# A change to a kernel

A Trainium2 kernel in raw Bass. Each change is traced through the code before it is run; then its result is given, and at the end why.

## The inputs

From the reference program:

~~~python
kernel_name = 'mk_adj_preln_d2_adj_r2_e70964'
_drawn_inputs = setup_inputs
def setup_inputs(seed: int=0):
    np.random.seed(seed)
    _w = jnp.asarray
    def _rec_inputs():
        import jax
        import jax.numpy as jnp
        _gk = jax.random.key(seed)
        x = -0.0005207 + 1.001 * jax.random.normal(jax.random.fold_in(_gk, 1), (4096, 128), jnp.float32)
        _a = jax.random.bernoulli(jax.random.fold_in(_gk, 2), 0.00195312, (4096, 4096))
        _a = jnp.logical_or(_a, jnp.swapaxes(_a, -1, -2))
        _a = jnp.logical_or(_a, jnp.eye(4096, dtype=bool))
        _af = _a.astype(jnp.float32)
        _af = _af * jax.random.uniform(jax.random.fold_in(_gk, 3), (4096, 4096), jnp.float32, 0.05, 2.05)
        adj = _af
        return (x, adj)
    x, adj = _rec_inputs()
    def _L0_gnn_setup():
        import jax, jax.numpy as jnp
        import numpy as np
        N = 4096
        D = 128
        CUTOFF = 1.0
        MU = 1.0
        SIGMA = 0.5
        def sensitivity(r, mu, sigma):
            return jnp.exp(-(1.0 / r - 1.0 / mu) ** 2 / (2.0 * sigma * sigma))
        key = jax.random.key(seed)
        k_z, k_d, k_w = jax.random.split(key, 3)
        z = jax.random.normal(k_z, (N, D), dtype=jnp.float32)
        dist_matrix = jax.random.uniform(k_d, (N, N), dtype=jnp.float32) * 2.0 + 0.05
        W = jax.random.normal(k_w, (D, D), dtype=jnp.float32)
        B = jnp.zeros((D,), dtype=jnp.float32)
        return {'z': z, 'dist_matrix': dist_matrix, 'W': W, 'B': B}
    _L0_gnn_all = _L0_gnn_setup()
    _L0_gnn_in = {k: v for k, v in _L0_gnn_all.items() if k in ('W', 'B')}
    del _L0_gnn_all
    def _L1_gnn_setup():
        import jax, jax.numpy as jnp
        import numpy as np
        N = 4096
        D_IN = 128
        D_OUT = 128
        key = jax.random.key(seed)
        k1, k2, k3 = jax.random.split(key, 3)
        x = jax.random.normal(k1, (N, D_IN), dtype=jnp.float32)
        adj = jax.random.uniform(k2, (N, N), dtype=jnp.float32)
        W = jax.random.normal(k3, (D_OUT, D_IN), dtype=jnp.float32) * (1.0 / np.sqrt(D_IN))
        return {'x': x, 'adj': adj, 'W': W}
    _L1_gnn_all = _L1_gnn_setup()
    _L1_gnn_in = {k: v for k, v in _L1_gnn_all.items() if k in ('W',)}
    del _L1_gnn_all
    return {'x': x, 'adj': adj, 'L0_gnn_W': _L0_gnn_in['W'], 'L0_gnn_B': _L0_gnn_in['B'], 'L1_gnn_W': _L1_gnn_in['W']}
def setup_inputs(seed=0):
    import zlib
    import numpy as np
    out = dict(_drawn_inputs(seed))
    spreads = {'L0_gnn_B': (0.0, 0.435)}
    factors = {}
    for name, (base, spread) in spreads.items():
        noise = np.random.default_rng([zlib.crc32(name.encode()), seed]).standard_normal(out[name].shape)
        drawn = base * np.exp(spread * noise) if base else spread * noise
        out[name] = jnp.asarray(drawn.astype(out[name].dtype))
    for name, factor in factors.items():
        out[name] = (out[name] * factor).astype(out[name].dtype)
    return out
~~~

## The kernel

This version passes the check below.

~~~python
from contextlib import ExitStack
import concourse.bass as bass
from concourse import mybir
P = 128
F32 = mybir.dt.float32
ALU = mybir.AluOpType
ACT = mybir.ActivationFunctionType
AX_X = mybir.AxisListType.X
EPS = 1e-5
CUTOFF = 1.0
LN_GUARD = 2.0 ** -30
G = 8
ORDER = [0, 1, 3, 4, 7, 2, 5, 6]
PHASES = [(0, 1, 0), (1, 2, 0), (3, 3, 3), (6, 2, 6)]
LATE = {
    0: [],
    3: [(3, 0, 0, True, False, 0), (4, 0, 1, False, False, 0), (5, 0, 2, False, True, 0)],
    6: [(1, 0, 3, True, False, 0), (2, 0, 4, False, True, 0), (3, 1, 3, True, False, 0), (4, 1, 4, False, True, 0),
        (5, 2, 3, True, False, 0), (5, 2, 4, False, True, 0), (6, 0, 5, True, True, 0), (7, 1, 5, True, True, 1),
        (7, 2, 5, True, True, 0)],
}
SHARE = {0: 0, 3: 1, 6: 3}
ADDS = {
    0: [],
    3: [(6, 0, 0), (7, "once", None)],
    6: [(3, 0, 0), (5, 1, 0), (6, 2, 0), (7, 0, 0), (G, "once", None), (G, 1, 1), (G, 2, 0)],
}
LATE_SLOTS = 3
RAW, KEPT, WTS = 4, 4, 4
AHEAD = 3
MUL_LAG = 3
def stored(known, slot=None):
    return [int(c >= known and slot in (None, p % KEPT)) for p, c in enumerate(ORDER)]
def at_once(known):
    return [int(c < known) for c in ORDER]
def per_step(items, known):
    return [sum(min(i[0], G - 1) == p for i in items[known]) for p in range(G)]
class Turn:
    def __init__(self, first, w, known):
        self.first, self.w, self.known = first, w, known
        self.row = first + w
    def blocks(self, p, per=1):
        return (self.first * G + p) * per + self.w * (G * per)
    def tally(self, events, p=0):
        before = sum(sum(events(k)) * n for f, n, k in PHASES if f < self.first)
        return before + self.w * sum(events(self.known)) + sum(events(self.known)[:p])
def build(nc, x, adj, w0, b0, w1, out):
    N, D = x.shape
    ROWS = N // G
    T = ROWS // P
    NT = N // P
    NB = G * G
    ctx = ExitStack()
    with ctx:
        def sb(name, shape):
            return ctx.enter_context(nc.sbuf_tensor(name, shape, F32))
        def ps(name, shape):
            return ctx.enter_context(nc.psum_tensor(name, shape, F32))
        def sem(name):
            return ctx.enter_context(nc.semaphore(name))
        spill = nc.dram_tensor("adj_t_spill", [G, G + 1, P, T, ROWS], F32, kind="Internal").ap()
        ident = sb("ident", [P, P])
        ones_row = sb("ones_row", [1, P])
        w0_sb = sb("w0_sb", [D, D])
        w1_sb = sb("w1_sb", [D, D])
        w1t = sb("w1t", [D, D])
        b_row = sb("b_row", [1, D])
        b_all = sb("b_all", [P, D])
        x1 = sb("x1", [P, NT, D])
        msg = sb("msg", [P, NT, D])
        support = sb("support", [P, NT, D])
        mixed = sb("mixed", [D, G, ROWS])
        raw = sb("raw", [P, RAW, T, ROWS])
        kept = sb("kept", [P, KEPT, T, ROWS])
        late = sb("late", [P, LATE_SLOTS, T, ROWS])
        wt = sb("wt", [P, WTS, T, ROWS])
        x1t = sb("x1t", [D, ROWS])
        x1_now = sb("x1_now", [P, T, D])
        hid = sb("hid", [P, T, D])
        hid_t = sb("hid_t", [D, ROWS])
        bn = sb("bn", [P, NT, 6])
        mv = sb("mv", [P, NT, 2])
        var0 = sb("var0", [P, NT])
        rs0 = sb("rs0", [P, NT])
        tmp0 = sb("tmp0", [P, NT])
        rowpart = sb("rowpart", [P, T, G])
        pows = sb("pows", [P, 2, T])
        inv = sb("inv", [P, 2, T])
        tmp1 = sb("tmp1", [P, 2, T])
        scale = sb("scale", [P, T])
        dinv = sb("dinv", [P, NT])
        mix_end = sb("mix_end", [D, 2, ROWS])
        fin = sb("fin", [P, 2, T, D])
        turned_ps = ps("turned_ps", [P, T, ROWS])
        acc0 = ps("acc0", [D, ROWS])
        acc_once = ps("acc_once", [D, ROWS])
        acc_late = ps("acc_late", [D, ROWS])
        side = ps("side", [P, ROWS])
        x_loaded = sem("x_loaded")
        w_loaded = sem("w_loaded")
        raw_loaded = [sem(f"raw_loaded{i}") for i in range(RAW)]
        spilled = [sem(f"spilled{i}") for i in range(KEPT)]
        late_loaded = [sem(f"late_loaded{i}") for i in range(LATE_SLOTS)]
        out_written = [sem(f"out_written{i}") for i in range(2)]
        ident_zeroed = sem("ident_zeroed")
        ident_done = sem("ident_done")
        turned = sem("turned")
        copied = sem("copied")
        summed = sem("summed")
        cut_done = sem("cut_done")
        ln_done = sem("ln_done")
        inv_done = sem("inv_done")
        quad_done = sem("quad_done")
        wt_done = sem("wt_done")
        acc0_done = sem("acc0_done")
        once_done = sem("once_done")
        late_done = sem("late_done")
        added = sem("added")
        x1_kept = sem("x1_kept")
        rows_summed = sem("rows_summed")
        x1t_copied = sem("x1t_copied")
        x1_turned = sem("x1_turned")
        x1_done = sem("x1_done")
        stats_done = sem("stats_done")
        moments_done = sem("moments_done")
        pows_done = sem("pows_done")
        pows_ln = sem("pows_ln")
        pows_exp = sem("pows_exp")
        newton = sem("newton")
        dinv_done = sem("dinv_done")
        scale_done = sem("scale_done")
        hid_done = sem("hid_done")
        hid_turned = sem("hid_turned")
        hid_t_done = sem("hid_t_done")
        sup_multiplied = sem("sup_multiplied")
        sup_done = sem("sup_done")
        small_mm = sem("small_mm")
        small_copied = sem("small_copied")
        bn_all = sem("bn_all")
        mv_all = sem("mv_all")
        var_all = sem("var_all")
        ln_all = sem("ln_all")
        exp_all = sem("exp_all")
        newton_all = sem("newton_all")
        h0_done = sem("h0_done")
        h0_turned = sem("h0_turned")
        h0_t_done = sem("h0_t_done")
        m_multiplied = sem("m_multiplied")
        msg_done = sem("msg_done")
        end_mixed = sem("end_mixed")
        end_added = sem("end_added")
        mix_turned = sem("mix_turned")
        out_summed = sem("out_summed")
        out_relu = sem("out_relu")
        out_done = sem("out_done")
        adj_blocks = adj.rearrange("(g a p) (c j) -> g c p a j", a=T, p=P, j=ROWS)
        x_rows = x.rearrange("(t p) d -> p t d", p=P)
        out_rows = out.rearrange("(g a p) d -> g p a d", a=T, p=P)
        NUM_ADDS = sum(n * len(ADDS[k]) for _, n, k in PHASES)
        NUM_LATE = sum(n * len(LATE[k]) for _, n, k in PHASES)
        LAST_KNOWN = PHASES[-1][2]
        END = [(r, c) for rows in (range(T), range(T, G)) for c in range(LAST_KNOWN, G) for r in rows]
        def turns(eng, turn, phases):
            for first, n, known in phases:
                if n == 1:
                    turn(Turn(first, 0, known))
                else:
                    with eng.Fori(0, n) as w:
                        turn(Turn(first, w, known))
        block = ctx.enter_context(nc.Block())
        @block.sync
        def _(sp):
            def load(t, p, n):
                if n >= RAW:
                    sp.wait_ge(cut_done, t.blocks(p - RAW + 1))
                sp.dma_start(raw[:, p % RAW], adj_blocks[t.row + p // G, ORDER[p % G]]).then_inc(raw_loaded[p % RAW], 16)
            def store(t, p):
                sp.wait_ge(copied, t.blocks(p + 1, 2))
                sp.dma_start(spill[t.row, 1 + ORDER[p]], kept[:, p % KEPT]).then_inc(spilled[p % KEPT], 16)
            def load_late(t, j):
                _, r, c, _, _, _ = LATE[t.known][j]
                jobs = t.tally(lambda k: per_step(LATE, k)) + j
                freed = jobs - LATE_SLOTS + 2 if j >= LATE_SLOTS else t.tally(lambda k: per_step(LATE, k)) + 1
                sp.wait_ge(late_done, freed)
                sp.dma_start(late[:, j % LATE_SLOTS], spill[t.w * SHARE[t.known] + r, 1 + c]).then_inc(late_loaded[j % LATE_SLOTS], 16)
            def wait_spilled(first):
                for slot in range(KEPT):
                    sp.wait_ge(spilled[slot], 16 * sum(n * sum(stored(k, slot)) for f, n, k in PHASES if f < first))
            def turn(t, last=False):
                jobs = LATE[t.known]
                for p in range(G):
                    if not (last and p + AHEAD >= G):
                        load(t, p + AHEAD, t.first * G + p + AHEAD)
                    if stored(t.known)[p]:
                        store(t, p)
                    for j, job in enumerate(jobs):
                        if job[0] == p + 1:
                            load_late(t, j)
            sp.dma_start(x1[:, 0:NT // 2], x_rows[:, 0:NT // 2]).then_inc(x_loaded, 16)
            sp.dma_start(x1[:, NT // 2:NT], x_rows[:, NT // 2:NT]).then_inc(x_loaded, 16)
            first = Turn(0, 0, 0)
            load(first, 0, 0)
            sp.dma_start(w0_sb[:], w0).then_inc(w_loaded, 16)
            sp.dma_start(w1_sb[:], w1).then_inc(w_loaded, 16)
            sp.dma_start(b_row[:], b0.rearrange("(a d) -> a d", a=1)).then_inc(w_loaded, 16)
            for n in range(1, AHEAD):
                load(first, n, n)
            for phase in PHASES[:-1]:
                wait_spilled(phase[0])
                turns(sp, turn, [phase])
            f, n, known = PHASES[-1]
            wait_spilled(f)
            turn(Turn(f, 0, known))
            turn(Turn(f, 1, known), last=True)
            wait_spilled(G)
            for j, (r, c) in enumerate(END):
                sp.wait_ge(late_done, NUM_LATE + j - LATE_SLOTS + 2)
                slot = (NUM_LATE + j) % LATE_SLOTS
                sp.dma_start(late[:, slot], spill[r, 1 + c]).then_inc(late_loaded[slot], 16)
            for r in range(G):
                sp.wait_ge(out_done, r + 1)
                sp.dma_start(out_rows[r], fin[:, r % 2]).then_inc(out_written[r % 2], 16)
            for b in range(2):
                sp.wait_ge(out_written[b], 16 * (G // 2))
        @block.gpsimd
        def _(pool):
            nc.gpsimd.memset(ident[:], 0.0).then_inc(ident_zeroed, 1)
            nc.gpsimd.memset(ones_row[:], 1.0).then_inc(x1_kept, 1)
            pool.wait_ge(ident_zeroed, 1)
            nc.gpsimd.affine_select(out=ident[:], in_=ident[:], compare_op=ALU.not_equal, fill=1.0, base=0,
                                    pattern=[[-1, P]], channel_multiplier=1).then_inc(ident_done, 1)
            nc.gpsimd.memset(mixed[:, 0:G // 2], 0.0).then_inc(once_done, 1)
            nc.gpsimd.memset(mixed[:, G // 2:G - 1], 0.0).then_inc(late_done, 1)
            nc.gpsimd.memset(mixed[:, G - 1:G], 0.0).then_inc(added, 1)
            with pool.Fori(0, G) as g:
                pool.wait_ge(x1_done, g + 1)
                nc.gpsimd.tensor_copy(x1[:, bass.ds(g * T, T), :], x1_now[:]).then_inc(x1_kept, 1)
        @block.tensor
        def _(pe):
            def turn_tile(t, p, q):
                n = t.first * G + p
                if q == 0:
                    pe.wait_ge(raw_loaded[p % RAW], (n // RAW + 1) * 16 + t.w * (16 * G // RAW))
                if q % 2 == 0 and n >= 1:
                    pe.wait_ge(copied, t.blocks(p - 1, 2) + q // 2 + 1)
                for a in range(T):
                    last = nc.tensor.transpose(turned_ps[:, q, a * P:(a + 1) * P],
                                               raw[:, p % RAW, a, q * P:(q + 1) * P], ident[:])
                if q % 2 == 1:
                    last.then_inc(turned, 1)
            def multiply_weights(t, p, tiles):
                c = ORDER[p % G]
                for q in tiles:
                    if q == 0:
                        pe.wait_ge(wt_done, t.blocks(p + 1))
                        if p == 0 and t.first >= 1:
                            pe.wait_ge(x1t_copied, t.row)
                    mm = nc.tensor.matmul(acc0[:], msg[:, c * T + q, :], wt[:, p % WTS, q, :],
                                          start=(p % G == 0 and q == 0), stop=(p % G == G - 1 and q == T - 1))
                    if q == T - 1:
                        mm.then_inc(acc0_done, 1)
            def mix_once(t, p):
                c, known = ORDER[p], at_once(t.known)
                begins, ends = sum(known[:p]) == 0, sum(known[p + 1:]) == 0
                pe.wait_ge(copied, t.blocks(p + 1, 2))
                if begins:
                    pe.wait_ge(added, t.tally(lambda k: per_step(ADDS, k)) + 1)
                if c == t.known - 1:
                    pe.wait_ge(sup_done, t.known)
                for q in range(T):
                    mm = nc.tensor.matmul(acc_once[:], support[:, c * T + q, :], kept[:, p % KEPT, q, :],
                                          start=(begins and q == 0), stop=(ends and q == T - 1))
                mm.then_inc(once_done, 1)
            def mix_late(t, j):
                _, r, c, begins, ends, bank = LATE[t.known][j]
                slot = j % LATE_SLOTS
                before = sum(n * len(LATE[k]) for f, n, k in PHASES if f < t.first) // LATE_SLOTS
                turn_loads = len(LATE[t.known]) // LATE_SLOTS
                pe.wait_ge(late_loaded[slot], (before + j // LATE_SLOTS + 1) * 16 + t.w * (16 * turn_loads))
                if c == t.known - 1:
                    pe.wait_ge(sup_done, t.known)
                if bank == 1:
                    pe.wait_ge(sup_done, t.row)
                if begins:
                    own = [i for i, a in enumerate(ADDS[t.known]) if a[2] == bank]
                    sums = [i for i, job in enumerate(LATE[t.known]) if job[3] and job[5] == bank]
                    k = sums.index(j)
                    pe.wait_ge(added, t.tally(lambda k: per_step(ADDS, k)) + 1 + (own[k - 1] + 1 if k else 0))
                acc = (acc_late, side)[bank]
                for q in range(T):
                    mm = nc.tensor.matmul(acc[:], support[:, c * T + q, :], late[:, slot, q, :],
                                          start=(begins and q == 0), stop=(ends and q == T - 1))
                mm.then_inc(late_done, 1)
            def turn_x1(g):
                pe.wait_ge(x1t_copied, g + 1)
                for a in range(T):
                    last = nc.tensor.transpose(side[:, a * P:(a + 1) * P], x1t[:, a * P:(a + 1) * P], ident[:])
                last.then_inc(x1_turned, 1)
            def turn_hid(g):
                pe.wait_ge(hid_done, g + 1)
                for a in range(T):
                    last = nc.tensor.transpose(side[:, a * P:(a + 1) * P], hid[:, a, :], ident[:])
                last.then_inc(hid_turned, 1)
            def multiply_support(g):
                pe.wait_ge(hid_t_done, g + 1)
                for a in range(T):
                    mm = nc.tensor.matmul(side[:, a * P:(a + 1) * P], hid_t[:, a * P:(a + 1) * P], w1t[:],
                                          start=True, stop=True)
                mm.then_inc(sup_multiplied, 1)
            def turn(t):
                for p in range(G):
                    n = t.first * G + p
                    for q in range(T):
                        turn_tile(t, p, q)
                        if t.first == 0 and q == 0:
                            turn_h0(p)
                        if t.first == 0 and q == 2:
                            multiply_msg(p)
                        if q == 1 and p >= 1 and at_once(t.known)[p - 1]:
                            mix_once(t, p - 1)
                        if q >= 2:
                            for k, j in enumerate(j for j, job in enumerate(LATE[t.known]) if job[0] == p):
                                if k == q - 2:
                                    mix_late(t, j)
                        if n >= MUL_LAG and q in (0, 3):
                            multiply_weights(t, p - MUL_LAG, (0, 1) if q == 0 else (2, 3))
                        if t.first >= 1:
                            if (p, q) == (3, 1):
                                turn_x1(t.row - 1)
                            if (p, q) == (4, 0):
                                turn_hid(t.row - 1)
                            if (p, q) == (4, 3):
                                multiply_support(t.row - 1)
            pe.wait_ge(ident_done, 1)
            pe.wait_ge(x1_kept, 1)
            pe.wait_ge(w_loaded, 48)
            nc.tensor.matmul(acc_once[:, 0:D], ones_row[:], b_row[:], start=True, stop=True)
            nc.tensor.transpose(acc_late[:, 0:D], w1_sb[:], ident[:]).then_inc(small_mm, 1)
            pe.wait_ge(small_copied, 1)
            def turn_h0(p):
                c = ORDER[p]
                pe.wait_ge(h0_done, p + 1)
                for a in range(T):
                    last = nc.tensor.transpose(acc_once[:, a * P:(a + 1) * P], support[:, c * T + a, :], ident[:])
                last.then_inc(h0_turned, 1)
            def multiply_msg(p):
                pe.wait_ge(h0_t_done, p + 1)
                if p >= 1:
                    pe.wait_ge(msg_done, p)
                for a in range(T):
                    last = nc.tensor.matmul(acc_late[:, a * P:(a + 1) * P], hid_t[:, a * P:(a + 1) * P], w0_sb[:],
                                            start=True, stop=True)
                last.then_inc(m_multiplied, 1)
            turns(pe, turn, PHASES)
            def mix_end_block(j):
                r, c = END[j]
                i = NUM_LATE + j
                pe.wait_ge(late_loaded[i % LATE_SLOTS], (i // LATE_SLOTS + 1) * 16)
                if j == 0:
                    pe.wait_ge(copied, 2 * NB)
                if r >= T and c == LAST_KNOWN:
                    pe.wait_ge(end_added, r - T + 1)
                for q in range(T):
                    mm = nc.tensor.matmul(turned_ps[:, r % T, :], support[:, c * T + q, :],
                                          late[:, i % LATE_SLOTS, q, :],
                                          start=(c == LAST_KNOWN and q == 0), stop=(c == G - 1 and q == T - 1))
                mm.then_inc(late_done, 1)
            def turn_out(r):
                pe.wait_ge(end_added, r + 1)
                if r >= 2:
                    pe.wait_ge(out_summed, r - 1)
                bank = (acc_once, acc_late)[r % 2]
                for a in range(T):
                    last = nc.tensor.transpose(bank[:, a * P:(a + 1) * P], mix_end[:, r % 2, a * P:(a + 1) * P],
                                               ident[:])
                last.then_inc(mix_turned, 1)
            end = Turn(G, 0, G)
            for p in range(MUL_LAG):
                multiply_weights(end, p - MUL_LAG, range(T))
            outs = 0
            for j, (r, c) in enumerate(END):
                if j == T:
                    pe.wait_ge(sup_done, G)
                mix_end_block(j)
                if j == 0:
                    turn_x1(G - 1)
                if j == 1:
                    turn_hid(G - 1)
                if j == 2:
                    multiply_support(G - 1)
                if j >= T + 1 and outs < G and END[j - 1][1] == G - 1:
                    turn_out(END[j - 1][0])
                    outs += 1
            turn_out(G - 1)
        @block.scalar
        def _(act):
            def copy_half(t, p, half):
                n = t.first * G + p
                act.wait_ge(turned, t.blocks(p, 2) + half + 1)
                if half == 0 and n >= KEPT:
                    act.wait_ge(cut_done, t.blocks(p - KEPT + 1))
                    done = max(p - KEPT + 1, 0)
                    if t.known:
                        act.wait_ge(once_done, t.tally(at_once, done) + 1)
                    slot = p % KEPT
                    act.wait_ge(spilled[slot], t.tally(lambda k: stored(k, slot), done) * 16)
                q = half * 2
                nc.scalar.copy(kept[:, p % KEPT, q:q + 2, :], turned_ps[:, q:q + 2, :]).then_inc(copied, 1)
            def log(t, p):
                v = wt[:, p % WTS]
                act.wait_ge(cut_done, t.blocks(p + 1))
                nc.scalar.activation(v, v, ACT.Ln, bias=LN_GUARD).then_inc(ln_done, 1)
            def invert(t, p):
                v = wt[:, p % WTS]
                act.wait_ge(ln_done, t.blocks(p + 1))
                nc.scalar.activation(v, v, ACT.Exp, scale=-1.0).then_inc(inv_done, 1)
            def weigh(t, p):
                v = wt[:, p % WTS]
                act.wait_ge(quad_done, t.blocks(p + 1))
                nc.scalar.activation(v, v, ACT.Exp, scale=-2.0, bias=-2.0).then_inc(wt_done, 1)
            def end_rows(g):
                act.wait_ge(hid_turned, g + 1)
                nc.scalar.copy(hid_t[:], side[:]).then_inc(hid_t_done, 1)
                act.wait_ge(pows_done, g + 1)
                nc.scalar.activation(inv[:], pows[:], ACT.Ln).then_inc(pows_ln, 1)
                act.wait_ge(pows_ln, g + 1)
                nc.scalar.activation(inv[:], inv[:], ACT.Exp, scale=-0.5).then_inc(pows_exp, 1)
            def turn(t):
                for p in range(G):
                    n = t.first * G + p
                    copy_half(t, p, 0)
                    if t.first == 0:
                        act.wait_ge(h0_turned, p + 1)
                        if p >= 1:
                            act.wait_ge(m_multiplied, p)
                        nc.scalar.copy(hid_t[:], acc_once[:]).then_inc(h0_t_done, 1)
                    copy_half(t, p, 1)
                    if n >= 2:
                        weigh(t, p - 2)
                    if t.first >= 1 and p == 4:
                        end_rows(t.row - 1)
                    if n >= 1:
                        log(t, p - 1)
                        invert(t, p - 1)
            nc.scalar.preload_act_table_set("natural_log_exp_and_others")
            act.wait_ge(small_mm, 1)
            nc.scalar.copy(w1t[:], acc_late[:, 0:D])
            nc.scalar.copy(b_all[:], acc_once[:, 0:D]).then_inc(small_copied, 1)
            act.wait_ge(var_all, 1)
            nc.scalar.activation(rs0[:], var0[:], ACT.Ln).then_inc(ln_all, 1)
            act.wait_ge(ln_all, 1)
            nc.scalar.activation(rs0[:], rs0[:], ACT.Exp, scale=-0.5).then_inc(exp_all, 1)
            turns(act, turn, PHASES)
            end = Turn(G, 0, G)
            weigh(end, -2)
            log(end, -1)
            invert(end, -1)
            weigh(end, -1)
            end_rows(G - 1)
        @block.vector
        def _(dve):
            def row_sum(t, p):
                n = t.first * G + p
                dve.wait_ge(raw_loaded[p % RAW], (n // RAW + 1) * 16 + t.w * (16 * G // RAW))
                if p == 0 and t.first >= 1:
                    dve.wait_ge(rows_summed, t.row)
                nc.vector.tensor_reduce(rowpart[:, :, p:p + 1], raw[:, p % RAW], AX_X, ALU.add).then_inc(summed, 1)
                if p == G - 1:
                    dve.wait_ge(summed, t.blocks(p + 1))
                    if t.first >= 1:
                        dve.wait_ge(pows_ln, t.row)
                    nc.vector.tensor_reduce(pows[:, 0, :], rowpart[:], AX_X, ALU.add).then_inc(rows_summed, 1)
            def cut(t, p):
                v = kept[:, p % KEPT]
                dve.wait_ge(copied, t.blocks(p + 1, 2))
                if t.first * G + p >= WTS:
                    dve.wait_ge(acc0_done, t.blocks(p - WTS + 1))
                nc.vector.scalar_tensor_tensor(out=wt[:, p % WTS], in0=v, scalar=CUTOFF, in1=v, op0=ALU.is_lt,
                                               op1=ALU.mult).then_inc(cut_done, 1)
            def quad(t, p):
                v = wt[:, p % WTS]
                dve.wait_ge(inv_done, t.blocks(p + 1))
                nc.vector.scalar_tensor_tensor(out=v, in0=v, scalar=-2.0, in1=v, op0=ALU.add,
                                               op1=ALU.mult).then_inc(quad_done, 1)
            def add_sum(t, i):
                _, r, bank = ADDS[t.known][i]
                if r == "once":
                    dve.wait_ge(once_done, t.tally(at_once, G) + 1)
                    acc, row = acc_once, t.row
                else:
                    nth = sum(a[1] != "once" for a in ADDS[t.known][:i])
                    j = [j for j, job in enumerate(LATE[t.known]) if job[4]][nth]
                    dve.wait_ge(late_done, t.tally(lambda k: per_step(LATE, k)) + j + 2)
                    acc, row = (acc_late, side)[bank], t.w * SHARE[t.known] + r
                dve.wait_ge(added, t.tally(lambda k: per_step(ADDS, k)) + i + 1)
                rows = mixed[:, bass.ds(row, 1), :] if not isinstance(row, int) else mixed[:, row:row + 1, :]
                nc.vector.tensor_tensor(rows, acc[:].rearrange("d (a i) -> d a i", a=1), rows,
                                        ALU.add).then_inc(added, 1)
            def copy_x1t(g):
                dve.wait_ge(acc0_done, (g + 1) * G)
                nc.vector.tensor_copy(x1t[:], acc0[:]).then_inc(x1t_copied, 1)
            def end_rows(g):
                dve.wait_ge(x1_turned, g + 1)
                dve.wait_ge(x1_kept, g + 1)
                rows = x1[:, bass.ds(g * T, T), :]
                nc.vector.tensor_tensor(x1_now[:], side[:].rearrange("p (a d) -> p a d", a=T), rows,
                                        ALU.add).then_inc(x1_done, 1)
                dve.wait_ge(x1_done, g + 1)
                for a in range(T):
                    last = nc.vector.bn_stats(bn[:, a, :], x1_now[:, a, :])
                last.then_inc(stats_done, 1)
                dve.wait_ge(rows_summed, g + 1)
                dve.wait_ge(stats_done, g + 1)
                nc.vector.tensor_scalar(pows[:, 0, :], pows[:, 0, :], 1.0, None, ALU.add)
                for a in range(T):
                    last = nc.vector.bn_aggr(mv[:, a, :], bn[:, a, :])
                last.then_inc(moments_done, 1)
                dve.wait_ge(moments_done, g + 1)
                for a in range(T):
                    last = nc.vector.tensor_scalar(hid[:, a, :], x1_now[:, a, :], mv[:, a, 0:1], 0.0,
                                                   ALU.subtract, ALU.max)
                last.then_inc(hid_done, 1)
                nc.vector.tensor_scalar(pows[:, 1, :], mv[:, 0:T, 1], EPS, None, ALU.add).then_inc(pows_done, 1)
            def newton_step(y, a, tmp, done, before):
                nc.vector.tensor_tensor(tmp, y, y, ALU.mult).then_inc(done, 1)
                dve.wait_ge(done, before + 1)
                nc.vector.scalar_tensor_tensor(out=tmp, in0=tmp, scalar=-0.5, in1=a, op0=ALU.mult,
                                               op1=ALU.mult).then_inc(done, 1)
                dve.wait_ge(done, before + 2)
                nc.vector.scalar_tensor_tensor(out=y, in0=tmp, scalar=1.5, in1=y, op0=ALU.add,
                                               op1=ALU.mult).then_inc(done, 1)
                dve.wait_ge(done, before + 3)
            def make_support(g):
                dve.wait_ge(pows_exp, g + 1)
                newton_step(inv[:], pows[:], tmp1[:], newton, g * 3)
                nc.vector.tensor_copy(dinv[:, bass.ds(g * T, T)], inv[:, 0, :]).then_inc(dinv_done, 1)
                nc.vector.tensor_tensor(scale[:], inv[:, 0, :], inv[:, 1, :], ALU.mult).then_inc(scale_done, 1)
                dve.wait_ge(scale_done, g + 1)
                dve.wait_ge(sup_multiplied, g + 1)
                for a in range(T):
                    last = nc.vector.tensor_scalar(support[:, bass.ds(g * T + a, 1), :], side[:, a * P:(a + 1) * P],
                                                   scale[:, a:a + 1], None, ALU.mult)
                last.then_inc(sup_done, 1)
            def make_h0(p):
                for a in range(ORDER[p] * T, ORDER[p] * T + T):
                    last = nc.vector.tensor_scalar(support[:, a, :], x1[:, a, :], mv[:, a, 0:1], 0.0,
                                                   ALU.subtract, ALU.max)
                last.then_inc(h0_done, 1)
            def make_msg(p):
                dve.wait_ge(m_multiplied, p + 1)
                for a in range(T):
                    n = ORDER[p] * T + a
                    last = nc.vector.scalar_tensor_tensor(out=msg[:, n, :], in0=acc_late[:, a * P:(a + 1) * P],
                                                          scalar=rs0[:, n:n + 1], in1=b_all[:], op0=ALU.mult,
                                                          op1=ALU.add)
                last.then_inc(msg_done, 1)
            def turn(t):
                for p in range(G):
                    n = t.first * G + p
                    if t.first >= 1 and p == 3:
                        copy_x1t(t.row - 1)
                    if n >= 2:
                        quad(t, p - 2)
                    if t.first >= 1 and p == 3:
                        end_rows(t.row - 1)
                    if t.first == 0 and p + 1 < G:
                        make_h0(p + 1)
                    row_sum(t, p)
                    for i, a in enumerate(ADDS[t.known]):
                        if a[0] == p:
                            add_sum(t, i)
                    cut(t, p)
                    if t.first >= 1 and p == 4:
                        make_support(t.row - 1)
                    if t.first == 0:
                        make_msg(p)
                for i, a in enumerate(ADDS[t.known]):
                    if a[0] == G:
                        add_sum(t, i)
            for h in range(2):
                dve.wait_ge(x_loaded, 32)
                for a in range(h * NT // 2, (h + 1) * NT // 2):
                    last = nc.vector.bn_stats(bn[:, a, :], x1[:, a, :])
            last.then_inc(bn_all, 1)
            dve.wait_ge(bn_all, 1)
            for a in range(NT):
                last = nc.vector.bn_aggr(mv[:, a, :], bn[:, a, :])
            last.then_inc(mv_all, 1)
            dve.wait_ge(mv_all, 1)
            nc.vector.tensor_scalar(var0[:], mv[:, :, 1], EPS, None, ALU.add).then_inc(var_all, 1)
            make_h0(0)
            dve.wait_ge(exp_all, 1)
            newton_step(rs0[:], var0[:], tmp0[:], newton_all, 0)
            dve.wait_ge(small_copied, 1)
            turns(dve, turn, PHASES)
            end = Turn(G, 0, G)
            quad(end, -2)
            quad(end, -1)
            copy_x1t(G - 1)
            end_rows(G - 1)
            make_support(G - 1)
            def add_end(r):
                dve.wait_ge(late_done, NUM_LATE + 2 + END.index((r, G - 1)))
                dve.wait_ge(added, NUM_ADDS + 1)
                if r >= 2:
                    dve.wait_ge(mix_turned, r - 1)
                nc.vector.tensor_tensor(mix_end[:, r % 2, :], turned_ps[:, r % T, :], mixed[:, r, :],
                                        ALU.add).then_inc(end_added, 1)
            def finish(r):
                dve.wait_ge(mix_turned, r + 1)
                if r == 0:
                    dve.wait_ge(x1_kept, G + 1)
                    dve.wait_ge(sup_done, G)
                    dve.wait_ge(dinv_done, G)
                if r >= 2:
                    dve.wait_ge(out_written[r % 2], 16 * (r // 2))
                rows = slice(r * T, r * T + T)
                bank = (acc_once, acc_late)[r % 2]
                nc.vector.tensor_tensor(fin[:, r % 2], bank[:].rearrange("p (a d) -> p a d", a=T),
                                        support[:, rows, :], ALU.add).then_inc(out_summed, 1)
                dve.wait_ge(out_summed, r + 1)
                for a in range(T):
                    last = nc.vector.tensor_scalar(fin[:, r % 2, a, :], fin[:, r % 2, a, :],
                                                   dinv[:, r * T + a:r * T + a + 1], 0.0, ALU.mult, ALU.max)
                last.then_inc(out_relu, 1)
                dve.wait_ge(out_relu, r + 1)
                nc.vector.tensor_tensor(fin[:, r % 2], fin[:, r % 2], x1[:, rows, :], ALU.add).then_inc(out_done, 1)
            for r in range(G):
                add_end(r)
                if r >= 1:
                    finish(r - 1)
            finish(G - 1)
_INS = ["x", "adj", "L0_gnn_W", "L0_gnn_B", "L1_gnn_W"]
def kernel(**inputs):
    import numpy as _np
    import concourse.bacc as _bacc
    from concourse import mybir as _mybir
    from concourse.bass_utils import run_bass_kernel_spmd as _run
    nc = _bacc.Bacc("TRN2", target_bir_lowering=False, num_devices=1)
    arrays, args = {}, []
    for name in _INS:
        a = _np.ascontiguousarray(inputs[name])
        arrays[f"in_{name}_dram"] = a
        args.append(nc.dram_tensor(f"in_{name}_dram", a.shape, _mybir.dt.from_np(a.dtype), kind="ExternalInput").ap())
    shape = inputs["x"].shape
    args.append(nc.dram_tensor("out_0_dram", shape, _mybir.dt.float32, kind="ExternalOutput").ap())
    build(nc, *args)
    r = _run(nc, [arrays], core_ids=[0])
    return r.results[0]["out_0_dram"]
~~~

## The check

Each version is built for the chip and then run in the instruction-level simulator with its race detector on. The run must end, and the outputs must be finite and agree with the reference within bounds. A version can fail by a data race, a semaphore race, a deadlock, NaN or inf, wrong values, a read of memory that it has not written, or a refusal by the build. The simulator fills memory that was never written with NaN and refuses most reads of bytes that still belong to an earlier tile. The race detector takes semaphore waits and drains, with what follows from them, as order. Queue order serves between TensorE's matmuls and transposes, except in the row-tile case below; on another engine it does not order a compute instruction's write after an earlier compute instruction's read, whatever the distance. It also counts as data races, when nothing orders them, two engines on one PSUM bank and 32-partition quadrant, reads included; two matmuls from different row tiles of one tiling mode into one bank and quadrant; and two Pool instructions in which different Q7 cores both read or both write the same 16 partitions, the cores being counted from each operand's start partition. A wait on an engine's compute instruction covers its earlier compute instructions. Most reads of SBUF or PSUM bytes last written under another tensor's name are refused, padding included.

## Change 1, to the kernel above

~~~diff
--- before.py
+++ after.py
@@ -312,25 +312,26 @@
                     n = t.first * G + p
                     for q in range(T):
                         turn_tile(t, p, q)
-                        if t.first == 0 and q == 0:
-                            turn_h0(p)
-                        if t.first == 0 and q == 2:
-                            multiply_msg(p)
-                        if q == 1 and p >= 1 and at_once(t.known)[p - 1]:
-                            mix_once(t, p - 1)
-                        if q >= 2:
-                            for k, j in enumerate(j for j, job in enumerate(LATE[t.known]) if job[0] == p):
-                                if k == q - 2:
-                                    mix_late(t, j)
-                        if n >= MUL_LAG and q in (0, 3):
-                            multiply_weights(t, p - MUL_LAG, (0, 1) if q == 0 else (2, 3))
-                        if t.first >= 1:
-                            if (p, q) == (3, 1):
-                                turn_x1(t.row - 1)
-                            if (p, q) == (4, 0):
-                                turn_hid(t.row - 1)
-                            if (p, q) == (4, 3):
-                                multiply_support(t.row - 1)
+                    if t.first == 0:
+                        turn_h0(p)
+                        if n >= MUL_LAG:
+                            multiply_weights(t, p - MUL_LAG, range(T))
+                        multiply_msg(p)
+                    if t.first >= 1 and p == 4:
+                        turn_hid(t.row - 1)
+                    if p >= 1 and at_once(t.known)[p - 1]:
+                        mix_once(t, p - 1)
+                    jobs = [j for j, job in enumerate(LATE[t.known]) if job[0] == p]
+                    if jobs:
+                        mix_late(t, jobs[0])
+                    if t.first >= 1 and p == 3:
+                        turn_x1(t.row - 1)
+                    if t.first >= 1:
+                        multiply_weights(t, p - MUL_LAG, range(T))
+                    if t.first >= 1 and p == 4:
+                        multiply_support(t.row - 1)
+                    if jobs[1:]:
+                        mix_late(t, jobs[1])
             pe.wait_ge(ident_done, 1)
             pe.wait_ge(x1_kept, 1)
             pe.wait_ge(w_loaded, 48)
~~~

### Trace

1. The diff has one hunk, in PE's `turn(t)`.
- Removed: work that ran between tiles, gated by `q`. Its targets are acc_once (`turn_h0`, `mix_once`), acc_late (`multiply_msg`, `mix_late`), acc0 (`multiply_weights`) and side (`turn_x1`, `turn_hid`, `multiply_support`, `mix_late` on bank 1).
- Added for row 0: four tiles, then `turn_h0(p)`, `multiply_weights(p-3)` for n >= 3, and `multiply_msg(p)`.
- Added for later rows: four tiles, `turn_hid` at p=4, `mix_once(p-1)`, `mix_late(jobs[0])`, `turn_x1` at p=3, `multiply_weights(p-3)`, `multiply_support` at p=4, `mix_late(jobs[1])`.
- No wait, increment, buffer, shape or size changes. Only PE's issue order moves.

2. Is any work dropped? The weights calls now use `range(T)`, so q=0 still waits and q=3 still increments `acc0_done` once. In LATE[6] the jobs per p are 1:[0], 2:[1], 3:[2], 4:[3], 5:[4,5], 6:[6], 7:[7,8]. In LATE[3], p = 3, 4 and 5 hold one job each. No p holds more than two, so `jobs[0]` and `jobs[1]` cover everything, in ascending j. Counts are preserved.

3. Row 0, p=0. Tiles 0 to 3 wait on raw slot 0 only, and `turned` reaches 2. `turn_h0(0)` waits `h0_done >= 1`, which the vector engine posts before its turns. ACT does `copy_half(0,0)`, waits `h0_turned >= 1`, copies acc_once to hid_t, and then does the second half. `multiply_msg(0)` waits `h0_t_done >= 1`, which is met.
Row 0, p=1. Tile q=2 waits `copied >= 2`, the second half of block 0, which follows ACT's hid_t copy. That copy needs `h0_turned >= 1`, issued by PE in p=0. Does putting all four tiles first close a loop here? It does not: everything needed was issued in the previous p.

4. Row 0, p=3. `multiply_weights(t,0)` waits `wt_done >= 1`. ACT's `weigh(t,0)` is in its turn 2, after `copy_half(2,1)`, and needs `quad(t,0)` from vector turn 2. Vector turn 2 is reached after `make_msg(1)`, which needs `m_multiplied >= 2` from PE p=1. The msg blocks read are covered by the earlier `pe.wait_ge(msg_done, p)` in `multiply_msg(2)`: value 2 covers blocks 0 and 1. Middle and last trips p=4..7 shift the same numbers by one.
For the banks, acc_once is overwritten by `turn_h0(p)` only after `multiply_msg(p-1)` waited `h0_t_done >= p`, and acc_late only after `msg_done >= p`. Row 0 closes.

5. Rows 1 and 2 have no `mix_once` and no late jobs. At p=2, `multiply_weights` for block -1 completes the previous row, so `acc0_done` reaches 8*row. At p=3 `turn_x1(row-1)` waits `x1t_copied >= row`, posted by `copy_x1t` at the head of vector turn 3, whose `acc0_done` wait is met. Next, `multiply_weights(0)` waits for the same value, so acc0 is not restarted under the reader.
At p=4 `turn_hid` waits `hid_done`, posted by vector `end_rows` in turn 3 after `x1_turned`, which PE gave at p=3. `multiply_support` waits `hid_t_done`, from ACT `end_rows` in turn 4 after `weigh(t,2)`. That weigh needs vector `quad(2)` at turn 4, which needs nothing later from PE. The side bank passes from PE to reader and back through `hid_done` and `hid_t_done`. Closed.

6. Rows 3 to 5: at p=3, `mix_late(t,0)` now stands before `turn_x1`. Its `begins` wait is `added >= tally + 1`, with k=0. That needs only the previous rows' adds: `(6,0,0)` at vector turn 6 and `(7,"once")` at turn 7, both before this row's turn 3. Its slot is loaded by SP at p=2 after `late_done` for earlier jobs. `mix_once(t,0)` at p=1 likewise needs earlier adds. The job with c=2 at p=5 waits `sup_done >= 3`, produced at vector turn 4 after `multiply_support` at p=4. These rows close.

7. Rows 6 and 7, known = 6. Row 6, w=0: adds before it are 3 rows * 2 = 6, so `added` stands at 6 + 1 = 7 after Pool's initial increment.
PE p=1 runs job 0 and p=2 runs job 1, which ends the first sum. At p=3 the order is tiles, `mix_once(2)`, `mix_late(t,2)`, then `turn_x1(5)`.
Job 2 is `(3, 1, 3, True, False, 0)`. For bank 0, own = [0,1,2,3,6] and sums = [0,2,4,6,8], so k=1. Its wait is `added >= 6 + 1 + (own[0] + 1)` = 8.

8. Who makes `added` 8? Only the vector engine's `add_sum(t,0)`, for ADDS[6] entry `(3, 0, 0)`, in vector turn 3. There the program order at p=3 is `copy_x1t(5)`, `quad(t,1)`, `end_rows(5)`, `row_sum`, and only then `add_sum(t,0)`. `end_rows(5)` begins with `dve.wait_ge(x1_turned, g + 1)`, that is `x1_turned >= 6`.
Can `x1_turned` be 6 already? `turn_x1` is called once per row from row 1: rows 1 to 5 give calls g=0..4, so the count is 5. The sixth is `turn_x1(5)`, which PE reaches only after `mix_late(t,2)`.
So PE waits at `added >= 8` with `turn_x1(5)` behind it, and the vector engine waits at `x1_turned >= 6` with the add behind it. In the removed code, `turn_x1` ran at (3,1) and the job at q=2, so the cycle was open.

9. Could PE's reorder window pass the wait? The Trainium skill's TensorE page says the pull-ahead moves LDWEIGHTS only, and matmuls stay in program order. A transpose is a matmul there, and its increment comes on completion. Nothing else increments either semaphore, so the cycle is certain on every schedule.

10. Among the remaining places in row 6: at p=5 jobs 4 and 5 would wait on add index 1 (vector turn 5). At p=7, job 7 on side waits `sup_done >= 6`, and job 8 waits on the add at turn 7. None is reached.

11. Weighing: work, counts and bank hand-overs in rows 0 to 5 hold, with each access behind the same semaphore as the step that needs it. The first fault is row 6, p=3: `mix_late(t, jobs[0])` ahead of `turn_x1`, a two-engine cycle through `added` and `x1_turned`. The run is forecast to stop there in deadlock.

Verdict before the run: it deadlocks (chance of passing: 2 in 100).

### Result

The version deadlocked.

~~~text
DeadlockException: Deadlock detected!
simulate(): machine quiescent with 21 timeline(s) still parked — deadlock:
  Core 0: DVE waits for PE, PE waits for DVE.
  The program has branches, so an instruction said to be still to come may never run.
  Core 0: DVE is stuck at I-3360 (EventSemaphore, just before kernel.py:507): x1_turned (Sem132) is 5 and must be >= 6. PE I-1590 (Matmult, kernel.py:297) would add 1, but comes 8 instructions after I-1580, where PE is stuck; 1 more instruction would add to it.
  Core 0: PE is stuck at I-1580 (Matmult, kernel.py:291): added (Sem128) is 7 and must be >= 8. DVE I-3402 (TensorTensor, kernel.py:498) would add 1, but comes 22 instructions after I-3360, where DVE is stuck; 6 more instructions would add to it.
  Core 0: ACT is stuck at I-2556 (EventSemaphore, just before kernel.py:409): turned (Sem117) is 104 and must be >= 105. PE I-1437 (Matmult, kernel.py:247) adds 1 on each pass of its loop, and PE is stuck in that loop at I-1580; 15 more instructions would add to it.
  Core 0: SP is stuck at I-418 (DMACopy, kernel.py:176): cut_done (Sem120) is 51 and must be >= 52. DVE I-3326 (TensorScalarPtr, kernel.py:479) 
~~~

## Trying a fix

Step 8 found it: DVE holds at x1_turned 5 of 6, in end_rows(5), while PE holds at added 7 of 8, in mix_late(t, 2). The repair can issue turn_x1(5) before that wait; moving the call above the first late job keeps the grouping.

~~~diff
--- before.py
+++ after.py
@@ -323,8 +323,8 @@
                         mix_once(t, p - 1)
                     jobs = [j for j, job in enumerate(LATE[t.known]) if job[0] == p]
+                    if t.first >= 1 and p == 3:
+                        turn_x1(t.row - 1)
                     if jobs:
                         mix_late(t, jobs[0])
-                    if t.first >= 1 and p == 3:
-                        turn_x1(t.row - 1)
                     if t.first >= 1:
                         multiply_weights(t, p - MUL_LAG, range(T))
~~~

With turn_x1(5) issued first, DVE passes end_rows(5) and reaches the add that PE awaits; turn_x1 itself needs only x1t_copied, posted earlier in that vector turn. No count or space changes. The hidden risk is row 6 at p=5 to 7, but the adds at vector turns 5, 6 and 7 need only late jobs of earlier p, and side passes through x1t_copied and sup_done as before, so a pass is very likely. Chance of passing: 94 in 100.

The patched version passed the check.

The run confirms that the cycle at p=3 is cured and that rows 6 and 7 and the end complete in the simulator, though the patched version was not run on a chip. The patch reorders two calls and adds no wait. It gives up only the late job's place before `turn_x1` at p=3. Issuing `turn_x1` before `mix_once`, where `turn_hid` stands at p=4, should break the cycle too, but that was not run.

## Why change 1 failed

The deciding rule comes from the code: waits in two in-order queues form a cycle when each stands ahead of the increment that the other needs. The passing kernel escaped because `turn_x1` sat at `(p, q) == (3, 1)` and the late job at q=2. A chip would very likely hang too, since the Trainium skill's page on debugging hangs lists unsatisfiable semaphore waits as a cause (not run).

The trace in hindsight. Steps 7 and 8 decided it: the wait for `added` to reach 8 and the count of five `turn_x1` calls both hold.

Step 10 is false in "jobs 4 and 5 would wait on add index 1". Job 5 is `(5, 2, 4, False, True, 0)` and begins no sum, so only job 4 has that wait.

Step 9 is false in "Nothing else increments either semaphore". Pool's memset also raises `added` once, already spent and counted in step 7.

The result supports steps 3 to 6: the stop came in row 6, so rows 0 to 5 passed their waits. The later places in step 10 were not reached in the failing run; the patched version passed through them.

To carry over. When work on an in-order queue is regrouped, check each wait moved ahead of an increment: ask whether the engine that must satisfy the wait first needs that increment, directly or through other engines, and count this for every phase, not only the early rows.
